# Second-norm operand splits redistributed between ScalarE and VectorE, paired LoRA merges on TensorE, and a token-tiled first up-projection

A Trainium2 kernel in raw Bass, reviewed for correctness before it was run.

## The reference

~~~python
import numpy as np
import jax
import jax.numpy as jnp
def _softmax(x, axis=-1):
    return jax.nn.softmax(x, axis=axis)
def _gelu(x):
    return jax.nn.gelu(x, approximate=True)
def _silu(x):
    return jax.nn.silu(x)
def _sigmoid(x):
    return jax.nn.sigmoid(x)
def _layernorm(x, axis=-1, eps=1e-05):
    m = jnp.mean(x, axis=axis, keepdims=True)
    v = jnp.var(x, axis=axis, keepdims=True)
    return (x - m) / jnp.sqrt(v + eps)
def _scatter_add(tgt, idx, src, axis=0):
    return tgt.at[idx].add(src)
def _segment_sum(src, seg, n):
    return jax.ops.segment_sum(src, seg, n)
kernel_name = 'mk_adaln_d1_jaxref_r8_2db6c0'
def setup_inputs(seed: int=0):
    np.random.seed(seed)
    _w = jnp.asarray
    def _L0_attn_setup():
        import jax, jax.numpy as jnp
        import numpy as np
        BH = 32
        BW = 32
        key = jax.random.key(seed)
        k1, k2, k3, k4 = jax.random.split(key, 4)
        B, S, K, N = (2, 256, 512, 512)
        data = jax.random.normal(k1, (B, S, K), dtype=jnp.float32)
        weight = jax.random.normal(k2, (N, K), dtype=jnp.float32) * 0.02
        bias = jax.random.normal(k3, (N,), dtype=jnp.float32) * 0.02
        Nb, Kb = (N // BH, K // BW)
        block_on = jax.random.uniform(k4, (Nb, Kb)) < 0.3
        mask = jnp.repeat(jnp.repeat(block_on, BH, axis=0), BW, axis=1).astype(jnp.int32)
        return {'data': data, 'mask': mask, 'weight': weight, 'bias': bias}
    _L0_attn_in = _L0_attn_setup()
    def _L0_ffn_setup():
        import jax, jax.numpy as jnp
        import numpy as np
        DIM = 512
        HID = 1376
        R = 16
        SCALING = 32.0 / 16.0
        def _lora_linear(x, w, a, b):
            base = jnp.einsum('bsd,od->bso', x, w)
            low = jnp.einsum('bsr,or->bso', jnp.einsum('bsd,rd->bsr', x, a), b)
            return base + low * SCALING
        key = jax.random.key(seed)
        ks = jax.random.split(key, 10)
        s_in = 1.0 / np.sqrt(DIM)
        s_hid = 1.0 / np.sqrt(HID)
        return {'x': jax.random.normal(ks[0], (4, 256, DIM), jnp.float32), 'w1': jax.random.normal(ks[1], (HID, DIM), jnp.float32) * s_in, 'w3': jax.random.normal(ks[2], (HID, DIM), jnp.float32) * s_in, 'w2': jax.random.normal(ks[3], (DIM, HID), jnp.float32) * s_hid, 'lora_A1': jax.random.normal(ks[4], (R, DIM), jnp.float32) * s_in, 'lora_B1': jax.random.normal(ks[5], (HID, R), jnp.float32) * 0.02, 'lora_A3': jax.random.normal(ks[6], (R, DIM), jnp.float32) * s_in, 'lora_B3': jax.random.normal(ks[7], (HID, R), jnp.float32) * 0.02, 'lora_A2': jax.random.normal(ks[8], (R, HID), jnp.float32) * s_hid, 'lora_B2': jax.random.normal(ks[9], (DIM, R), jnp.float32) * 0.02}
    _L0_ffn_in = _L0_ffn_setup()
    _L0_c = _w((lambda *s: np.random.randn(*s).astype(np.float32) * 0.05)(2, 512))
    _L0_wmod = _w((lambda *s: np.random.randn(*s).astype(np.float32) * 0.05)(512, 6 * 512) * 512 ** (-0.5))
    _d = {'L0_attn_data': _L0_attn_in['data'], 'L0_attn_mask': _L0_attn_in['mask'], 'L0_attn_weight': _L0_attn_in['weight'], 'L0_attn_bias': _L0_attn_in['bias'], 'L0_ffn_w1': _L0_ffn_in['w1'], 'L0_ffn_w3': _L0_ffn_in['w3'], 'L0_ffn_w2': _L0_ffn_in['w2'], 'L0_ffn_lora_A1': _L0_ffn_in['lora_A1'], 'L0_ffn_lora_B1': _L0_ffn_in['lora_B1'], 'L0_ffn_lora_A3': _L0_ffn_in['lora_A3'], 'L0_ffn_lora_B3': _L0_ffn_in['lora_B3'], 'L0_ffn_lora_A2': _L0_ffn_in['lora_A2'], 'L0_ffn_lora_B2': _L0_ffn_in['lora_B2'], 'L0_c': _L0_c, 'L0_wmod': _L0_wmod}
    _x0 = _d['L0_attn_data']
    _d['L0_attn_data'] = jax.random.normal(jax.random.fold_in(jax.random.key(seed), 1), (2, 512, 512), dtype=_x0.dtype)
    del _x0
    return _d
def reference(L0_attn_data, L0_attn_mask, L0_attn_weight, L0_attn_bias, L0_ffn_w1, L0_ffn_w3, L0_ffn_w2, L0_ffn_lora_A1, L0_ffn_lora_B1, L0_ffn_lora_A3, L0_ffn_lora_B3, L0_ffn_lora_A2, L0_ffn_lora_B2, L0_c, L0_wmod):
    def _L0_attn_ref(data, mask, weight, bias):
        import jax, jax.numpy as jnp
        import numpy as np
        BH = 32
        BW = 32
        N, K = weight.shape
        Nb, Kb = (N // BH, K // BW)
        bm = mask.reshape(Nb, BH, Kb, BW).sum(axis=(1, 3)) > 0
        wb = weight.reshape(Nb, BH, Kb, BW) * bm[:, None, :, None].astype(weight.dtype)
        w = wb.reshape(N, K)
        out = jnp.einsum('bsk,nk->bsn', data, w) + bias
        return out
    def _L0_ffn_ref(x, w1, w3, w2, lora_A1, lora_B1, lora_A3, lora_B3, lora_A2, lora_B2):
        import jax, jax.numpy as jnp
        import numpy as np
        DIM = 512
        HID = 1376
        R = 16
        SCALING = 32.0 / 16.0
        def _lora_linear(x, w, a, b):
            base = jnp.einsum('bsd,od->bso', x, w)
            low = jnp.einsum('bsr,or->bso', jnp.einsum('bsd,rd->bsr', x, a), b)
            return base + low * SCALING
        h1 = _lora_linear(x, w1, lora_A1, lora_B1)
        h3 = _lora_linear(x, w3, lora_A3, lora_B3)
        g = jax.nn.silu(h1) * h3
        return _lora_linear(g, w2, lora_A2, lora_B2)
    x = L0_attn_data
    mod = (_silu(L0_c) @ L0_wmod).reshape(L0_c.shape[0], 6, 1, -1)
    sa, ca, ga, sb, cb, gb = (mod[:, 0], mod[:, 1], mod[:, 2], mod[:, 3], mod[:, 4], mod[:, 5])
    ga = (2 * (ga >= 0) - 1) * jnp.maximum(jnp.abs(ga), 0.25)
    gb = (2 * (gb >= 0) - 1) * jnp.maximum(jnp.abs(gb), 0.25)
    h = _layernorm(x, axis=-1) * (1 + ca) + sa
    x = x + ga * _L0_attn_ref(h, L0_attn_mask, L0_attn_weight, L0_attn_bias)
    h = _layernorm(x, axis=-1) * (1 + cb) + sb
    x = x + gb * _L0_ffn_ref(h, L0_ffn_w1, L0_ffn_w3, L0_ffn_w2, L0_ffn_lora_A1, L0_ffn_lora_B1, L0_ffn_lora_A3, L0_ffn_lora_B3, L0_ffn_lora_A2, L0_ffn_lora_B2)
    return x
_drawn_inputs = setup_inputs
def setup_inputs(seed=0):
    import zlib
    import numpy as np
    out = dict(_drawn_inputs(seed))
    spreads = {}
    factors = {'L0_attn_bias': 8.0}
    for name, (base, spread) in spreads.items():
        noise = np.random.default_rng([zlib.crc32(name.encode()), seed]).standard_normal(out[name].shape)
        drawn = base * np.exp(spread * noise) if base else spread * noise
        out[name] = jnp.asarray(drawn.astype(out[name].dtype))
    for name, factor in factors.items():
        out[name] = (out[name] * factor).astype(out[name].dtype)
    return out
~~~

## The kernel before

This version passed the check below.

~~~python
from contextlib import ExitStack
import numpy as np
import concourse.bass as bass
from concourse import mybir
P = 128
ALU = mybir.AluOpType
ACT = mybir.ActivationFunctionType
AX = mybir.AxisListType
F32 = mybir.dt.float32
F32R = mybir.dt.float32r
I32 = mybir.dt.int32
B, S, D, HID, R = 2, 512, 512, 1376, 16
BLOCK = 32
SCALING = 32.0 / 16.0
EPS = 1e-05
GATE_MIN = 0.25
KT = D // P
T = S // P
TILES = B * T
NORMS = 2 * TILES
HT = -(-HID // P)
WIDTH = [min(P, HID - j * P) for j in range(HT)]
NB = D // BLOCK
SLOTS = 5
WORK = 4
EARLY_TILES = 2
RANKS = 4 * R
SHIFT_A, SCALE_A, GATE_A, SHIFT_F, SCALE_F, GATE_F = range(6)
QUAD = 32
BOTH = 0
MOD_PASSES = [[(SHIFT_A, BOTH), (SCALE_A, BOTH)],
              [(GATE_A, 1), (GATE_A, 2)],
              [(SHIFT_F, BOTH), (SCALE_F, BOTH), (GATE_F, 1), (GATE_F, 2)]]
A2_COLS = -(-HT // 2) * P
LORA_B2, LORA_B13, LORA_A13, LORA_A2 = 0, D, D + HID, D + HID + D
LORA_COLS = LORA_A2 + A2_COLS
LORA_EARLY = 2
LORA_CUTS = [(LORA_B2, LORA_B13 + P), (LORA_A13, LORA_A2 + P), (LORA_B13 + P, LORA_A13), (LORA_A2 + P, LORA_COLS)]
BLOCK_ONES, KEEP_B, KEEP_A, KEEP_BIAS = 0, P, P + 1, P + 2
CONST_COLS = P + 3
MERGES = [("merge", r) for r in range(3 * HT)]
STEP_TURNS = {1: (8,), 2: (9,), 3: (10,), 4: (11,), 6: (12, 13), 7: (14,), 8: (15,)}
STEP_ATTN = {2: 4, 3: 5, 4: 6, 5: 7}
STEP_MOMENTS = {0: (8,), 1: (9, 10), 2: (11, 12), 3: (13,), 4: (14,), 5: (15,)}
STEP_GATES_READ = 7
MAKER = {"h": {5: "dve", 7: "dve"}, "high": {5: "dve", 7: "dve"}, "low": {n: "dve" for n in (1, 2, 3, 6, 7)}}
POOL_ADDS = {"x1": (0, 1, 2), "x2": (T, T + 2)}
def side_jobs():
    jobs = [("mod", 0), ("mask", 0), ("cols", 0), ("mod", 1), *MERGES[0:2], ("cols", 1), MERGES[2]]
    for s in range(HT):
        jobs += MERGES[3 * (s + 1):3 * (s + 2)]
        jobs += [("norm", n) for n in STEP_TURNS.get(s, ())]
        if s in STEP_ATTN:
            jobs.append(("attn", STEP_ATTN[s]))
    return jobs
SIDE_JOBS = side_jobs()
SIDE = {job: n for n, job in enumerate(SIDE_JOBS)}
def build(nc, x, mask, weight, bias, ffn, lora, c, wmod, identity, consts, out):
    x_rows = x.rearrange("(b p t) d -> b p t d", b=B, p=P)
    out_rows = out.rearrange("b (p t) d -> b p t d", p=P)
    wmod_rows = wmod.rearrange("(k p) n -> p k n", p=P)
    with ExitStack() as ctx:
        def sb(name, shape, dt=F32, at=ctx):
            return at.enter_context(nc.sbuf_tensor(name, shape, dt))
        def sem(name):
            return ctx.enter_context(nc.semaphore(name))
        xt = sb("xt", [P, B, T, D])
        ht_hi = [sb(f"ht_hi{b}", [P, KT, S], F32R) for b in range(B)]
        ht_lo = [sb(f"ht_lo{b}", [P, KT, S], F32R) for b in range(B)]
        work = sb("work", [P, WORK, D])
        raw = sb("raw", [P, SLOTS, D])
        g = sb("g", [P, S])
        g_hi = [sb(f"g_hi{n}", [P, S], F32R) for n in range(2)]
        g_lo = [sb(f"g_lo{n}", [P, S], F32R) for n in range(2)]
        gate_row = sb("gate_row", [P, B, D])
        parts = sb("parts", [P, LORA_COLS], F32R)
        shift = sb("shift", [P, 2, KT, B])
        one_plus = sb("one_plus", [P, 2, KT, B])
        stats = sb("stats", [P, 2, 6])
        moments = sb("moments", [P, NORMS, 2])
        var_eps = sb("var_eps", [P, NORMS])
        rstd = sb("rstd", [P, NORMS])
        minus_half = sb("minus_half", [P, 1])
        def weight_tiles(js, at):
            for j in js:
                for n in range(2):
                    up_hi[n].append(sb(f"w{n}_hi{j}", [P, KT, WIDTH[j]], F32R, at))
                    up_lo[n].append(sb(f"w{n}_lo{j}", [P, KT, WIDTH[j]], F32R, at))
                down_hi.append(sb(f"w2_hi{j}", [P, D], F32R, at))
                down_lo.append(sb(f"w2_lo{j}", [P, D], F32R, at))
        up_hi, up_lo, down_hi, down_lo = [[], []], [[], []], [], []
        weight_tiles(range(EARLY_TILES), ctx)
        with ExitStack() as early:
            mask_sb = sb("mask_sb", [P, KT, D], I32, at=early)
            wa = sb("wa", [P, KT, D], at=early)
            wmod_sb = sb("wmod_sb", [P, KT, 6 * D], at=early)
            lora_raw = sb("lora_raw", [P, LORA_COLS], at=early)
            const = sb("const", [P, CONST_COLS], at=early)
            mask_part = sb("mask_part", [P, KT * NB], at=early)
            block_on = sb("block_on", [P, KT * NB], at=early)
            ct = sb("ct", [P, KT, B], at=early)
            silu_c = sb("silu_c", [P, KT, 1 + B, QUAD], at=early)
            mod_rows = sb("mod_rows", [2 * QUAD, D], at=early)
            bias_raw = sb("bias_raw", [2, D], at=early)
            wa_hi = [sb(f"wa_hi{k}", [P, D], F32R, at=early) for k in range(KT)]
            wa_lo = [sb(f"wa_lo{k}", [P, D], F32R, at=early) for k in range(KT)]
            gates = sb("gates", [P, D], at=early)
            ident = sb("ident", [P, P], at=early)
            bias_parts = sb("bias_parts", [2, D], F32R, at=early)
            ones = sb("ones", [2, P], F32R, at=early)
        weight_tiles(range(EARLY_TILES, HT), ctx)
        acc = [ctx.enter_context(nc.psum_tensor(f"acc{t}", [P, D], F32)) for t in range(T)]
        up_a = ctx.enter_context(nc.psum_tensor("up_a", [P, S], F32))
        up_b = ctx.enter_context(nc.psum_tensor("up_b", [P, S], F32))
        side = [ctx.enter_context(nc.psum_tensor(f"side{n}", [P, 512], F32)) for n in range(2)]
        c_loaded = sem("c_loaded")
        const_loaded = sem("const_loaded")
        ident_loaded = sem("ident_loaded")
        bias_loaded = sem("bias_loaded")
        mask_loaded = sem("mask_loaded")
        lora_loaded = [sem(f"lora_loaded{n}") for n in range(len(LORA_CUTS))]
        silu_c_ready = sem("silu_c_ready")
        bias_high_ready = sem("bias_high_ready")
        bias_ready = sem("bias_ready")
        ones_ready = sem("ones_ready")
        parts_high_ready = sem("parts_high_ready")
        parts_kept = sem("parts_kept")
        parts_ready = sem("parts_ready")
        mask_summed = sem("mask_summed")
        mask_out = sem("mask_out")
        block_on_ready = sem("block_on_ready")
        wa_masked = sem("wa_masked")
        wa_high_ready = sem("wa_high_ready")
        wa_ready = sem("wa_ready")
        mod_out = sem("mod_out")
        gates_ready = sem("gates_ready")
        cols_ready = sem("cols_ready")
        cols_out = sem("cols_out")
        gate_abs_ready = sem("gate_abs_ready")
        mod_rows_ready = sem("mod_rows_ready")
        silu_c_cleared = sem("silu_c_cleared")
        gate_sign_ready = sem("gate_sign_ready")
        gate_row_ready = sem("gate_row_ready")
        stats_ready = sem("stats_ready")
        moments_ready = sem("moments_ready")
        exponent_ready = sem("exponent_ready")
        variance_ready = sem("variance_ready")
        rstd_ready = sem("rstd_ready")
        normed = sem("normed")
        turned = sem("turned")
        made = {(what, maker): sem(f"{what}_ready_{maker}" if maker else f"{what}_ready")
                for what in MAKER for maker in ["", *sorted(set(MAKER[what].values()))]}
        attn_out = sem("attn_out")
        attn_gated = sem("attn_gated")
        merge_out = sem("merge_out")
        merged = sem("merged")
        w_high_ready = sem("w_high_ready")
        w_ready = sem("w_ready")
        h1_out = sem("h1_out")
        silu_ready = sem("silu_ready")
        h3_out = sem("h3_out")
        g_ready = sem("g_ready")
        g_high_ready = sem("g_high_ready")
        g_low_ready = sem("g_low_ready")
        down_out = sem("down_out")
        down_gated = sem("down_gated")
        rows_added = {(x, maker): sem(f"{x}_ready_{maker}") for x in POOL_ADDS for maker in ("pool", "dve")}
        stored = sem("stored")
        x_loaded = [sem(f"x_loaded{b}") for b in range(B)]
        wmod_a_loaded = [sem(f"wmod_a_loaded{k}") for k in range(KT)]
        wmod_gate_loaded = sem("wmod_gate_loaded")
        wmod_f_loaded = [sem(f"wmod_f_loaded{k}") for k in range(KT)]
        wa_loaded = [sem(f"wa_loaded{k}") for k in range(KT)]
        raw_loaded = [sem(f"raw_loaded{n}") for n in range(SLOTS)]
        side_read = {"mask": block_on_ready, "cols": cols_ready, "attn": attn_gated,
                     "merge": merged}
        def f32(ap):
            return ap.bitcast(F32)
        def weight_parts(r):
            j, n = divmod(r, 3)
            if n < 2:
                src = raw[:, r % SLOTS, 0:KT * WIDTH[j]].rearrange("p (k n) -> p k n", k=KT)
                return src, up_hi[n][j][:], up_lo[n][j][:]
            return raw[0:WIDTH[j], r % SLOTS], down_hi[j][0:WIDTH[j]], down_lo[j][0:WIDTH[j]]
        def tile_of(n):
            return n // TILES, n % T, n // T % 2
        def done(what, n):
            makers = MAKER[what]
            maker = makers.get(n, "")
            return made[what, maker], sum(makers.get(m, "") == maker for m in range(n + 1))
        def added(x, n):
            by_pool = sum(m in POOL_ADDS[x] for m in range(n + 1))
            if n in POOL_ADDS[x]:
                return rows_added[x, "pool"], by_pool
            return rows_added[x, "dve"], n + 1 - by_pool
        def mod_bank(n):
            return up_b if n == 2 else side[SIDE[("mod", n)] % 2]
        block = ctx.enter_context(nc.Block())
        @block.sync
        def _(sp):
            sp.dma_start(xt[:, 0], x_rows[0]).then_inc(x_loaded[0], 16)
            sp.dma_start(mask_sb[:], mask).then_inc(mask_loaded, 16)
            for k in range(KT):
                sp.dma_start(wmod_sb[:, k, 0:GATE_A * D], wmod_rows[:, k, 0:GATE_A * D]).then_inc(wmod_a_loaded[k], 16)
            gate_cols = slice(GATE_A * D, SHIFT_F * D)
            sp.dma_start(wmod_sb[:, :, gate_cols], wmod_rows[:, :, gate_cols]).then_inc(wmod_gate_loaded, 16)
            for k in range(KT):
                sp.dma_start(wa[:, k], weight[:, k]).then_inc(wa_loaded[k], 16)
            def load_lora(n):
                lo, hi = LORA_CUTS[n]
                sp.dma_start(lora_raw[:, lo:hi], lora[:, lo:hi]).then_inc(lora_loaded[n], 16)
            for n in range(LORA_EARLY):
                load_lora(n)
            for k in range(KT):
                sp.dma_start(wmod_sb[:, k, SHIFT_F * D:], wmod_rows[:, k, SHIFT_F * D:]).then_inc(wmod_f_loaded[k], 16)
            for r in range(3 * HT):
                if r == 3:
                    for n in range(LORA_EARLY, len(LORA_CUTS)):
                        load_lora(n)
                elif r == 5:
                    sp.dma_start(xt[:, 1], x_rows[1]).then_inc(x_loaded[1], 16)
                if r >= SLOTS:
                    sp.wait_ge(w_ready, r - SLOTS + 1)
                sp.dma_start(raw[:, r % SLOTS], ffn[r]).then_inc(raw_loaded[r % SLOTS], 16)
            for n in range(TILES):
                sp.wait_ge(*added("x2", n))
                sp.dma_start(out_rows[n // T, :, n % T], xt[:, n // T, n % T]).then_inc(stored, 16)
            sp.wait_ge(stored, 16 * TILES)
        @block.gpsimd
        def _(pool):
            nc.gpsimd.memset(silu_c[:], 0.0).then_inc(silu_c_cleared, 1)
            nc.gpsimd.memset(minus_half[:], -0.5).then_inc(exponent_ready, 1)
            pool.wait_ge(exponent_ready, 1)
            def root(i):
                pool.wait_ge(moments_ready, i + 1)
                nc.gpsimd.tensor_scalar(var_eps[:, i:i + 1], moments[:, i, 1:2], EPS, None,
                                        ALU.add).then_inc(variance_ready, 1)
                pool.wait_ge(variance_ready, i + 1)
                nc.gpsimd.tensor_tensor(rstd[:, i:i + 1], var_eps[:, i:i + 1], minus_half[:],
                                        ALU.pow).then_inc(rstd_ready, 1)
            def low(n):
                b, t, _ = tile_of(n)
                pool.wait_ge(*done("high", n))
                nc.gpsimd.tensor_tensor(
                    ht_lo[b][:, :, t * P:(t + 1) * P], work[:, n % WORK].rearrange("p (k s) -> p k s", k=KT),
                    f32(ht_hi[b][:, :, t * P:(t + 1) * P]), ALU.subtract).then_inc(made["low", ""], 1)
            def gate_rows(n, roots, lows):
                pool.wait_ge(gates_ready, n // B + 1)
                pool.wait_ge(rstd_ready, roots)
                pool.wait_ge(made["low", ""], lows)
                if n >= B:
                    pool.wait_ge(attn_gated, T * (n - B + 1))
                nc.gpsimd.partition_broadcast(gate_row[:, n % B], gates[n * QUAD:n * QUAD + 1]
                                              ).then_inc(gate_row_ready, 1)
                pool.wait_ge(gate_row_ready, n + 1)
            def add_rows(x, n, gated):
                b, t = divmod(n, T)
                pool.wait_ge(gated, n + 1)
                nc.gpsimd.tensor_tensor(xt[:, b, t], work[:, t], xt[:, b, t], ALU.add
                                        ).then_inc(rows_added[x, "pool"], 1)
            for i in range(T):
                root(i)
            low(0)
            gate_rows(0, 4, 1)
            add_rows("x1", 0, attn_gated)
            add_rows("x1", 1, attn_gated)
            root(4)
            root(5)
            add_rows("x1", 2, attn_gated)
            root(6)
            root(7)
            gate_rows(1, 8, 1)
            low(4)
            low(5)
            gate_rows(2, 8, 3)
            root(8)
            root(9)
            low(8)
            root(10)
            low(9)
            root(11)
            root(12)
            low(10)
            root(13)
            low(11)
            root(14)
            root(15)
            gate_rows(3, NORMS, 7)
            for i in range(12, NORMS):
                low(i)
            for n in POOL_ADDS["x2"]:
                add_rows("x2", n, down_gated)
        @block.scalar
        def _(act):
            act.dma_start(ident[:], identity).then_inc(ident_loaded, 16)
            act.dma_start(ct[:], c).then_inc(c_loaded, 16)
            act.dma_start(const[:], consts).then_inc(const_loaded, 16)
            act.dma_start(bias_raw[:], bias).then_inc(bias_loaded, 16)
            act.wait_ge(c_loaded, 16)
            act.wait_ge(silu_c_cleared, 1)
            nc.scalar.activation(silu_c[:, :, BOTH, 0:B], ct[:], ACT.Silu).then_inc(silu_c_ready, 1)
            nc.scalar.activation(silu_c[:, :, 1:1 + B, 0], ct[:], ACT.Silu).then_inc(silu_c_ready, 1)
            act.wait_ge(bias_loaded, 16)
            nc.scalar.activation(bias_parts[:], bias_raw[:], ACT.Copy).then_inc(bias_high_ready, 1)
            def modulation(n):
                act.wait_ge(mod_out, 2 * n + 1)
                if n:
                    act.wait_ge(cols_out, n)
                nc.scalar.activation(mod_rows[:], mod_bank(2 * n)[0:2 * QUAD], ACT.Copy
                                     ).then_inc(mod_rows_ready, 1)
            def modulate(i):
                b, t, second = tile_of(i)
                act.wait_ge(turned, i + 1)
                act.wait_ge(cols_ready, second + 1)
                src = side[SIDE[("norm", i)] % 2] if i >= TILES else acc[i % T]
                for k in range(KT):
                    last = nc.scalar.activation(
                        work[:, i % WORK, k * P:(k + 1) * P], src[:, k * P:(k + 1) * P], ACT.Identity,
                        bias=shift[:, second, k, b:b + 1], scale=one_plus[:, second, k, b:b + 1])
                last.then_inc(made["h", ""], 1)
            def high(i):
                b, t, second = tile_of(i)
                act.wait_ge(*done("h", i))
                if second:
                    act.wait_ge(attn_out, T * (b + 1))
                nc.scalar.activation(ht_hi[b][:, :, t * P:(t + 1) * P],
                                     work[:, i % WORK].rearrange("p (k s) -> p k s", k=KT),
                                     ACT.Copy).then_inc(made["high", ""], 1)
            def weight_high(r):
                act.wait_ge(merged, r + 1)
                src, dst, _ = weight_parts(r)
                nc.scalar.activation(dst, src, ACT.Copy).then_inc(w_high_ready, 1)
            def gate_abs(n):
                rows = slice(n * 2 * QUAD, (n + 1) * 2 * QUAD)
                act.wait_ge(mod_out, n + 2)
                nc.scalar.activation(g[rows], mod_bank(n + 1)[rows], ACT.Abs, scale=2.0
                                     ).then_inc(gate_abs_ready, 1)
            def lora_high(n):
                lo, hi = LORA_CUTS[n]
                act.wait_ge(lora_loaded[n], 16)
                nc.scalar.activation(parts[:, lo:hi], lora_raw[:, lo:hi], ACT.Copy).then_inc(parts_high_ready, 1)
            def masked_weight_high(k):
                act.wait_ge(wa_masked, k + 1)
                nc.scalar.activation(wa_hi[k][:], wa[:, k], ACT.Copy).then_inc(wa_high_ready, 1)
            modulation(0)
            modulate(0)
            high(0)
            for k in range(KT):
                masked_weight_high(k)
            gate_abs(0)
            modulate(1)
            high(1)
            lora_high(0)
            modulate(2)
            high(2)
            lora_high(1)
            modulate(3)
            high(3)
            weight_high(0)
            modulation(1)
            gate_abs(1)
            modulate(4)
            high(4)
            modulate(6)
            high(6)
            weight_high(1)
            lora_high(2)
            lora_high(3)
            weight_high(2)
            for s in range(B * HT):
                w = WIDTH[s % HT]
                more = s + 1 < HT
                act.wait_ge(h1_out, s + 1)
                if s:
                    act.wait_ge(g_low_ready, s)
                else:
                    act.wait_ge(gates_ready, 2)
                nc.scalar.activation(g[0:w], up_a[0:w], ACT.Silu).then_inc(silu_ready, 1)
                if more:
                    weight_high(3 * (s + 1))
                act.wait_ge(g_ready, s + 1)
                nc.scalar.activation(g_hi[s % 2][0:w], g[0:w], ACT.Copy).then_inc(g_high_ready, 1)
                if more:
                    weight_high(3 * (s + 1) + 1)
                    weight_high(3 * (s + 1) + 2)
                for n in STEP_TURNS.get(s, ()):
                    modulate(n)
                    high(n)
        @block.vector
        def _(dve):
            def moment(i):
                b, t, second = tile_of(i)
                if second:
                    dve.wait_ge(*added("x1", T * b + t))
                else:
                    dve.wait_ge(x_loaded[b], 16)
                if i >= 2:
                    dve.wait_ge(moments_ready, i - 1)
                nc.vector.bn_stats(stats[:, i % 2], xt[:, b, t]).then_inc(stats_ready, 1)
                dve.wait_ge(stats_ready, i + 1)
                nc.vector.bn_aggr(moments[:, i], stats[:, i % 2]).then_inc(moments_ready, 1)
            def norm(i):
                b, t, _ = tile_of(i)
                dve.wait_ge(rstd_ready, i + 1)
                if i >= WORK:
                    dve.wait_ge(*done("low", i - WORK))
                nc.vector.tensor_scalar(work[:, i % WORK], xt[:, b, t], moments[:, i, 0:1], rstd[:, i:i + 1],
                                        ALU.subtract, ALU.mult).then_inc(normed, 1)
            def modulate(n):
                b, _, second = tile_of(n)
                dve.wait_ge(cols_ready, second + 1)
                dve.wait_ge(turned, n + 1)
                src = side[SIDE[("norm", n)] % 2] if n >= TILES else acc[n % T]
                for k in range(KT):
                    last = nc.vector.tensor_scalar(
                        work[:, n % WORK, k * P:(k + 1) * P], src[:, k * P:(k + 1) * P],
                        one_plus[:, second, k, b:b + 1], shift[:, second, k, b:b + 1], ALU.mult, ALU.add)
                last.then_inc(made["h", "dve"], 1)
            def high(n):
                b, t, second = tile_of(n)
                dve.wait_ge(*done("h", n))
                if second:
                    dve.wait_ge(attn_out, T * (b + 1))
                nc.vector.tensor_copy(ht_hi[b][:, :, t * P:(t + 1) * P],
                                      work[:, n % WORK].rearrange("p (k s) -> p k s", k=KT)
                                      ).then_inc(made["high", "dve"], 1)
            def low(n):
                b, t, _ = tile_of(n)
                dve.wait_ge(*done("high", n))
                nc.vector.tensor_tensor(
                    ht_lo[b][:, :, t * P:(t + 1) * P], work[:, n % WORK].rearrange("p (k s) -> p k s", k=KT),
                    f32(ht_hi[b][:, :, t * P:(t + 1) * P]), ALU.subtract).then_inc(made["low", "dve"], 1)
            def columns(n):
                dve.wait_ge(cols_out, n + 1)
                src = side[SIDE[("cols", n)] % 2][:, 0:KT * 2 * QUAD].rearrange("p (k g b) -> p k g b", k=KT, g=2)
                nc.vector.tensor_copy(shift[:, n], src[:, :, 0, 0:B])
                nc.vector.tensor_scalar(one_plus[:, n], src[:, :, 1, 0:B], 1.0, None, ALU.add
                                        ).then_inc(cols_ready, 1)
            def attn_end(a):
                b, t = divmod(a, T)
                dve.wait_ge(attn_out, a + 1)
                dve.wait_ge(gate_row_ready, b + 1)
                src = side[SIDE[("attn", a)] % 2] if a >= T else acc[a]
                nc.vector.tensor_tensor(work[:, t], src[:], gate_row[:, b], ALU.mult).then_inc(attn_gated, 1)
                if a in POOL_ADDS["x1"]:
                    return
                dve.wait_ge(attn_gated, a + 1)
                nc.vector.tensor_tensor(xt[:, b, t], work[:, t], xt[:, b, t], ALU.add
                                        ).then_inc(rows_added["x1", "dve"], 1)
            def merge(r):
                src, _, _ = weight_parts(r)
                rows = WIDTH[r // 3] if r % 3 == 2 else P
                cols = D if r % 3 == 2 else KT * WIDTH[r // 3]
                dve.wait_ge(raw_loaded[r % SLOTS], 16 * (r // SLOTS + 1))
                dve.wait_ge(merge_out, r + 1)
                w = raw[0:rows, r % SLOTS, 0:cols]
                nc.vector.scalar_tensor_tensor(w, side[SIDE[("merge", r)] % 2][0:rows, 0:cols], SCALING, w,
                                               ALU.mult, ALU.add).then_inc(merged, 1)
            def weight_low(r):
                src, high, low = weight_parts(r)
                dve.wait_ge(w_high_ready, r + 1)
                nc.vector.tensor_tensor(low, src, f32(high), ALU.subtract).then_inc(w_ready, 1)
            def down_end(n):
                b, t = divmod(n, T)
                dve.wait_ge(down_out, n + 1)
                dve.wait_ge(gate_row_ready, B + b + 1)
                if b:
                    dve.wait_ge(*added("x2", n - T))
                nc.vector.tensor_tensor(work[:, t], acc[t][:], gate_row[:, b], ALU.mult).then_inc(down_gated, 1)
                if n in POOL_ADDS["x2"]:
                    return
                dve.wait_ge(down_gated, n + 1)
                nc.vector.tensor_tensor(xt[:, b, t], work[:, t], xt[:, b, t], ALU.add
                                        ).then_inc(rows_added["x2", "dve"], 1)
            moment(0)
            moment(1)
            norm(0)
            moment(2)
            norm(1)
            moment(3)
            norm(2)
            norm(3)
            dve.wait_ge(const_loaded, 16)
            nc.vector.tensor_scalar(ones[:], const[0:2, 0:P], 0.0, 1.0, ALU.mult, ALU.add).then_inc(ones_ready, 1)
            dve.wait_ge(bias_high_ready, 1)
            nc.vector.scalar_tensor_tensor(bias_parts[:], f32(bias_parts[:]), const[0:2, KEEP_BIAS:KEEP_BIAS + 1],
                                           bias_raw[:], ALU.mult, ALU.add).then_inc(bias_ready, 1)
            dve.wait_ge(mask_loaded, 16)
            nc.vector.tensor_reduce(mask_part[:], mask_sb[:].rearrange("p k (n c) -> p (k n) c", c=BLOCK),
                                    AX.X, ALU.add).then_inc(mask_summed, 1)
            dve.wait_ge(mask_out, 1)
            nc.vector.tensor_scalar(block_on[:], side[SIDE[("mask", 0)] % 2][:, 0:KT * NB], 0.0, None,
                                    ALU.is_gt).then_inc(block_on_ready, 1)
            columns(0)
            dve.wait_ge(block_on_ready, 1)
            def mask_weight(k):
                dve.wait_ge(wa_loaded[k], 16)
                blocks = wa[:, k].rearrange("p (n c) -> p n c", c=BLOCK)
                nc.vector.tensor_tensor(blocks, blocks,
                                        block_on[:, k * NB:(k + 1) * NB].unsqueeze(2).broadcast_to([P, NB, BLOCK]),
                                        ALU.mult).then_inc(wa_masked, 1)
            for k in range(KT):
                mask_weight(k)
            for k in range(KT):
                dve.wait_ge(wa_high_ready, k + 1)
                nc.vector.tensor_tensor(wa_lo[k][:], wa[:, k], f32(wa_hi[k][:]), ALU.subtract).then_inc(wa_ready, 1)
            def gates_of(n):
                rows = slice(n * 2 * QUAD, (n + 1) * 2 * QUAD)
                dve.wait_ge(gate_abs_ready, n + 1)
                nc.vector.tensor_scalar(gates[rows], mod_bank(n + 1)[rows], 0.0, -0.5,
                                        ALU.is_ge, ALU.add).then_inc(gate_sign_ready, 1)
                dve.wait_ge(gate_sign_ready, n + 1)
                nc.vector.scalar_tensor_tensor(gates[rows], g[rows], 2 * GATE_MIN, gates[rows], ALU.max, ALU.mult
                                               ).then_inc(gates_ready, 1)
            def lora_part(n):
                lo, hi = LORA_CUTS[n]
                keep = KEEP_A if n % 2 else KEEP_B
                dve.wait_ge(parts_high_ready, n + 1)
                nc.vector.scalar_tensor_tensor(parts[:, lo:hi], f32(parts[:, lo:hi]), const[:, keep:keep + 1],
                                               lora_raw[:, lo:hi], ALU.mult, ALU.add).then_inc(parts_ready, 1)
            gates_of(0)
            low(1)
            attn_end(0)
            lora_part(0)
            low(2)
            attn_end(1)
            moment(4)
            lora_part(1)
            low(3)
            norm(4)
            moment(5)
            attn_end(2)
            norm(5)
            attn_end(3)
            moment(6)
            merge(0)
            norm(6)
            moment(7)
            weight_low(0)
            norm(7)
            columns(1)
            modulate(5)
            modulate(7)
            high(5)
            high(7)
            merge(1)
            low(6)
            low(7)
            weight_low(1)
            gates_of(1)
            lora_part(2)
            lora_part(3)
            merge(2)
            for s in range(B * HT):
                w = WIDTH[s % HT]
                more = s + 1 < HT
                if s == STEP_GATES_READ:
                    dve.wait_ge(gate_row_ready, 2 * B)
                if s + 1 <= HT:
                    weight_low(3 * (s + 1) - 1)
                if more:
                    merge(3 * (s + 1))
                    weight_low(3 * (s + 1))
                dve.wait_ge(silu_ready, s + 1)
                dve.wait_ge(h3_out, s + 1)
                nc.vector.tensor_tensor(g[0:w], up_b[0:w], g[0:w], ALU.mult).then_inc(g_ready, 1)
                if more:
                    merge(3 * (s + 1) + 1)
                    merge(3 * (s + 1) + 2)
                dve.wait_ge(g_high_ready, s + 1)
                nc.vector.tensor_tensor(g_lo[s % 2][0:w], g[0:w], f32(g_hi[s % 2][0:w]),
                                        ALU.subtract).then_inc(g_low_ready, 1)
                if more:
                    weight_low(3 * (s + 1) + 1)
                if s in STEP_ATTN:
                    attn_end(STEP_ATTN[s])
                for n in STEP_MOMENTS.get(s, ()):
                    moment(n)
                for n in STEP_TURNS.get(s + 1, ()):
                    norm(n)
                if s == HT:
                    for n in range(T):
                        down_end(n)
            for n in range(T, TILES):
                down_end(n)
        @block.tensor
        def _(pe):
            def free_side(job):
                n = SIDE[job]
                if n >= 2:
                    kind, index = SIDE_JOBS[n - 2]
                    if kind == "norm":
                        pe.wait_ge(*done("h", index))
                    elif kind == "mod":
                        pe.wait_ge(*((gates_ready, 1) if index else (mod_rows_ready, 1)))
                    else:
                        pe.wait_ge(side_read[kind], index + 1)
                return side[n % 2]
            def turn(i):
                dst = free_side(("norm", i)) if i >= TILES else acc[i % T]
                pe.wait_ge(normed, i + 1)
                for k in range(KT):
                    last = nc.tensor.transpose(dst[:, k * P:(k + 1) * P], work[:, i % WORK, k * P:(k + 1) * P],
                                               ident[:])
                last.then_inc(turned, 1)
            def modulation(n):
                dst = up_b if n == 2 else free_side(("mod", n))
                for k in range(KT):
                    if n != 1:
                        pe.wait_ge((wmod_f_loaded if n else wmod_a_loaded)[k], 16)
                    elif k == 0:
                        pe.wait_ge(wmod_gate_loaded, 16)
                    for q, (vector, variant) in enumerate(MOD_PASSES[n]):
                        last = nc.tensor.matmul(dst[q * QUAD:(q + 1) * QUAD], silu_c[:, k, variant],
                                                wmod_sb[:, k, vector * D:(vector + 1) * D],
                                                start=(k == 0), stop=(k == KT - 1))
                last.then_inc(mod_out, 1)
            def columns(n):
                dst = free_side(("cols", n))
                pe.wait_ge(mod_rows_ready, n + 1)
                for k in range(KT):
                    last = nc.tensor.transpose(dst[:, k * 2 * QUAD:(k + 1) * 2 * QUAD],
                                               mod_rows[:, k * P:(k + 1) * P], ident[0:2 * QUAD, 0:2 * QUAD])
                last.then_inc(cols_out, 1)
            def attention(a):
                b, t = divmod(a, T)
                dst = free_side(("attn", a)) if a >= T else acc[a]
                pe.wait_ge(*done("high", TILES * b + t))
                nc.tensor.matmul(dst[:], ones[:], bias_parts[:], start=True, stop=False)
                passes = [(ht_hi, wa_hi), (ht_hi, wa_lo), (ht_lo, wa_hi)]
                for n, (h, wa_part) in enumerate(passes):
                    if n == 2:
                        pe.wait_ge(*done("low", TILES * b + t))
                    for k in range(KT):
                        if a == 0 and n < 2:
                            pe.wait_ge((wa_high_ready, wa_ready)[n], k + 1)
                        last = nc.tensor.matmul(dst[:], h[b][:, k, t * P:(t + 1) * P], wa_part[k][:], start=False,
                                                stop=(n == 2 and k == KT - 1))
                last.then_inc(attn_out, 1)
            def merge(r):
                j, n = divmod(r, 3)
                w = WIDTH[j]
                dst = free_side(("merge", r))
                if n < 2:
                    rows = slice(n * RANKS, (n + 1) * RANKS)
                    for k in range(KT):
                        last = nc.tensor.matmul(dst[:, k * w:(k + 1) * w],
                                                parts[rows, LORA_A13 + k * P:LORA_A13 + (k + 1) * P],
                                                parts[rows, LORA_B13 + j * P:LORA_B13 + j * P + w],
                                                start=True, stop=True)
                else:
                    rows = slice((j % 2) * RANKS, (j % 2 + 1) * RANKS)
                    at = LORA_A2 + (j // 2) * P
                    last = nc.tensor.matmul(dst[0:w], parts[rows, at:at + w], parts[rows, LORA_B2:LORA_B2 + D],
                                            start=True, stop=True)
                last.then_inc(merge_out, 1)
            def up(s, n, dst, signal):
                b, j = divmod(s, HT)
                w = WIDTH[j]
                pe.wait_ge(w_high_ready, 3 * j + n + 1)
                for m, (weight, h) in enumerate([(up_hi, ht_hi), (up_lo, ht_hi), (up_hi, ht_lo)]):
                    if m == 1:
                        pe.wait_ge(w_ready, 3 * j + n + 1)
                    elif m == 2 and s == 0:
                        pe.wait_ge(*done("low", 5))
                        pe.wait_ge(*done("low", 7))
                    for k in range(KT):
                        last = nc.tensor.matmul(dst[0:w], weight[n][j][:, k], h[b][:, k],
                                                start=(m == 0 and k == 0), stop=(m == 2 and k == KT - 1))
                last.then_inc(signal, 1)
            def down(s, t):
                b, j = divmod(s, HT)
                w = WIDTH[j]
                pe.wait_ge(g_low_ready, s + 1)
                pe.wait_ge(w_ready, 3 * j + 3)
                if j == 0:
                    pe.wait_ge(*((down_gated, t + 1) if b else (attn_gated, t + 1)))
                hi, lo = (h[s % 2][0:w, t * P:(t + 1) * P] for h in (g_hi, g_lo))
                nc.tensor.matmul(acc[t][:], hi, down_hi[j][0:w], start=(j == 0), stop=False)
                nc.tensor.matmul(acc[t][:], hi, down_lo[j][0:w], start=False, stop=False)
                last = nc.tensor.matmul(acc[t][:], lo, down_hi[j][0:w], start=False, stop=(j == HT - 1))
                if j == HT - 1:
                    last.then_inc(down_out, 1)
            pe.wait_ge(ident_loaded, 16)
            for i in range(T):
                turn(i)
            pe.wait_ge(silu_c_ready, 2)
            modulation(0)
            pe.wait_ge(const_loaded, 16)
            pe.wait_ge(mask_summed, 1)
            nc.tensor.matmul(free_side(("mask", 0))[:, 0:KT * NB], const[:, BLOCK_ONES:BLOCK_ONES + P], mask_part[:],
                             start=True, stop=True).then_inc(mask_out, 1)
            columns(0)
            modulation(1)
            pe.wait_ge(ones_ready, 1)
            pe.wait_ge(bias_ready, 1)
            attention(0)
            attention(1)
            attention(2)
            attention(3)
            pe.wait_ge(parts_ready, LORA_EARLY)
            merge(0)
            merge(1)
            modulation(2)
            turn(4)
            turn(5)
            columns(1)
            turn(6)
            turn(7)
            pe.wait_ge(*done("high", 6))
            pe.wait_ge(*done("high", 7))
            for s in range(B * HT):
                more = s + 1 < HT
                if s == HT:
                    pe.wait_ge(*done("low", NORMS - 1))
                if s:
                    pe.wait_ge(silu_ready, s)
                up(s, 0, up_a, h1_out)
                if s == 0:
                    merge(2)
                    pe.wait_ge(parts_ready, 3)
                if more:
                    merge(3 * (s + 1))
                pe.wait_ge(*((g_ready, s) if s else (gates_ready, 2)))
                up(s, 1, up_b, h3_out)
                if more:
                    merge(3 * (s + 1) + 1)
                for t in range(T):
                    if s:
                        down(s - 1, t)
                    if t == 1 and more:
                        if s == 0:
                            pe.wait_ge(parts_ready, len(LORA_CUTS))
                        merge(3 * (s + 1) + 2)
                for n in STEP_TURNS.get(s, ()):
                    turn(n)
                if s in STEP_ATTN:
                    attention(STEP_ATTN[s])
            for t in range(T):
                down(B * HT - 1, t)
def launch_inputs(x, mask, weight, bias, w1, w3, w2, a1, b1, a3, b3, a2, b2, c, wmod):
    def by_feature(m):
        return m.reshape(KT, P, -1).transpose(1, 0, 2)
    ffn = np.zeros((3 * HT, P, D), np.float32)
    for j, w in enumerate(WIDTH):
        for n, up in enumerate((w1, w3)):
            ffn[3 * j + n, :, 0:KT * w] = by_feature(up[j * P:j * P + w].T).reshape(P, KT * w)
        ffn[3 * j + 2, 0:w] = w2[:, j * P:j * P + w].T
    def stack(rows):
        return np.tile(rows, (RANKS // R, 1))
    lora = np.zeros((P, LORA_COLS), np.float32)
    for n, (a, b) in enumerate(((a1, b1), (a3, b3))):
        rows = slice(n * RANKS, (n + 1) * RANKS)
        lora[rows, LORA_B13:LORA_B13 + HID] = stack(b.T)
        lora[rows, LORA_A13:LORA_A13 + D] = stack(a)
        lora[rows, LORA_B2:LORA_B2 + D] = stack(b2.T)
    for j, w in enumerate(WIDTH):
        at = LORA_A2 + (j // 2) * P
        lora[(j % 2) * RANKS:(j % 2 + 1) * RANKS, at:at + w] = stack(a2[:, j * P:j * P + w])
    p = np.arange(P)
    consts = np.zeros((P, CONST_COLS), np.float32)
    consts[:, BLOCK_ONES:BLOCK_ONES + P] = p[:, None] // BLOCK == p // BLOCK
    consts[:, KEEP_B] = -(p // (2 * R) % 2)
    consts[:, KEEP_A] = -(p // R % 2)
    consts[:, KEEP_BIAS] = -(p % 2)
    return {
        "x": x.reshape(B * S, D),
        "mask": by_feature(mask.T),
        "weight": by_feature(weight.T),
        "bias": np.tile(bias, (2, 1)),
        "ffn": ffn,
        "lora": lora,
        "c": by_feature(c.T),
        "wmod": wmod,
        "identity": np.eye(P, dtype=np.float32),
        "consts": consts,
    }
def kernel(L0_attn_data, L0_attn_mask, L0_attn_weight, L0_attn_bias, L0_ffn_w1, L0_ffn_w3, L0_ffn_w2,
           L0_ffn_lora_A1, L0_ffn_lora_B1, L0_ffn_lora_A3, L0_ffn_lora_B3, L0_ffn_lora_A2, L0_ffn_lora_B2,
           L0_c, L0_wmod):
    import concourse.bacc as bacc
    from concourse.bass_utils import run_bass_kernel_spmd
    given = (L0_attn_data, L0_attn_mask, L0_attn_weight, L0_attn_bias, L0_ffn_w1, L0_ffn_w3, L0_ffn_w2,
             L0_ffn_lora_A1, L0_ffn_lora_B1, L0_ffn_lora_A3, L0_ffn_lora_B3, L0_ffn_lora_A2, L0_ffn_lora_B2,
             L0_c, L0_wmod)
    nc = bacc.Bacc("TRN2", target_bir_lowering=False, num_devices=1, dynamic_dma_scratch_size=1024)
    arrays, args = {}, {}
    for name, a in launch_inputs(*(np.asarray(g) for g in given)).items():
        a = np.ascontiguousarray(a)
        arrays[f"in_{name}"] = a
        args[name] = nc.dram_tensor(f"in_{name}", a.shape, mybir.dt.from_np(a.dtype), kind="ExternalInput").ap()
    out = nc.dram_tensor("out", (B, S, D), F32, kind="ExternalOutput").ap()
    build(nc, out=out, **args)
    return run_bass_kernel_spmd(nc, [arrays], core_ids=[0]).results[0]["out"]
~~~

## The change

The change shortens the stretch between the attention half and the FFN loop. It moves the high-part rounding of tile 6 from ScalarE to VectorE and reorders VectorE's modulate and high calls, so that finished token tiles appear sooner. The first up-projection pass then starts on each 128-token tile as that tile becomes ready, in the order 1, 0, 3, 2, instead of waiting for all of them. The LoRA merges for w1 and w3 are issued alternately on two row halves of the array into the two side banks, so that they can overlap.

~~~diff
--- before.py
+++ after.py
@@ -42,9 +42,9 @@
 STEP_TURNS = {1: (8,), 2: (9,), 3: (10,), 4: (11,), 6: (12, 13), 7: (14,), 8: (15,)}
 STEP_ATTN = {2: 4, 3: 5, 4: 6, 5: 7}
 STEP_MOMENTS = {0: (8,), 1: (9, 10), 2: (11, 12), 3: (13,), 4: (14,), 5: (15,)}
 STEP_GATES_READ = 7
-MAKER = {"h": {5: "dve", 7: "dve"}, "high": {5: "dve", 7: "dve"}, "low": {n: "dve" for n in (1, 2, 3, 6, 7)}}
+MAKER = {"h": {5: "dve", 7: "dve"}, "high": {5: "dve", 6: "dve", 7: "dve"}, "low": {n: "dve" for n in (1, 2, 3, 6, 7)}}
 POOL_ADDS = {"x1": (0, 1, 2), "x2": (T, T + 2)}
 def side_jobs():
     jobs = [("mod", 0), ("mask", 0), ("cols", 0), ("mod", 1), *MERGES[0:2], ("cols", 1), MERGES[2]]
     for s in range(HT):
@@ -361,9 +361,8 @@
             gate_abs(1)
             modulate(4)
             high(4)
             modulate(6)
-            high(6)
             weight_high(1)
             lora_high(2)
             lora_high(3)
             weight_high(2)
@@ -539,12 +538,13 @@
             weight_low(0)
             norm(7)
             columns(1)
             modulate(5)
+            high(5)
             modulate(7)
-            high(5)
             high(7)
             merge(1)
+            high(6)
             low(6)
             low(7)
             weight_low(1)
             gates_of(1)
@@ -636,25 +636,27 @@
                             pe.wait_ge((wa_high_ready, wa_ready)[n], k + 1)
                         last = nc.tensor.matmul(dst[:], h[b][:, k, t * P:(t + 1) * P], wa_part[k][:], start=False,
                                                 stop=(n == 2 and k == KT - 1))
                 last.then_inc(attn_out, 1)
-            def merge(r):
-                j, n = divmod(r, 3)
+            def merge_up(j):
                 w = WIDTH[j]
-                dst = free_side(("merge", r))
-                if n < 2:
-                    rows = slice(n * RANKS, (n + 1) * RANKS)
-                    for k in range(KT):
-                        last = nc.tensor.matmul(dst[:, k * w:(k + 1) * w],
+                dst = [free_side(("merge", 3 * j + n)) for n in range(2)]
+                for k in range(KT):
+                    for n in range(2):
+                        rows = slice(n * RANKS, (n + 1) * RANKS)
+                        last = nc.tensor.matmul(dst[n][:, k * w:(k + 1) * w],
                                                 parts[rows, LORA_A13 + k * P:LORA_A13 + (k + 1) * P],
                                                 parts[rows, LORA_B13 + j * P:LORA_B13 + j * P + w],
                                                 start=True, stop=True)
-                else:
-                    rows = slice((j % 2) * RANKS, (j % 2 + 1) * RANKS)
-                    at = LORA_A2 + (j // 2) * P
-                    last = nc.tensor.matmul(dst[0:w], parts[rows, at:at + w], parts[rows, LORA_B2:LORA_B2 + D],
-                                            start=True, stop=True)
-                last.then_inc(merge_out, 1)
+                        if k == KT - 1:
+                            last.then_inc(merge_out, 1)
+            def merge_down(j):
+                w = WIDTH[j]
+                dst = free_side(("merge", 3 * j + 2))
+                rows = slice((j % 2) * RANKS, (j % 2 + 1) * RANKS)
+                at = LORA_A2 + (j // 2) * P
+                nc.tensor.matmul(dst[0:w], parts[rows, at:at + w], parts[rows, LORA_B2:LORA_B2 + D],
+                                 start=True, stop=True).then_inc(merge_out, 1)
             def up(s, n, dst, signal):
                 b, j = divmod(s, HT)
                 w = WIDTH[j]
                 pe.wait_ge(w_high_ready, 3 * j + n + 1)
@@ -663,11 +665,15 @@
                         pe.wait_ge(w_ready, 3 * j + n + 1)
                     elif m == 2 and s == 0:
                         pe.wait_ge(*done("low", 5))
                         pe.wait_ge(*done("low", 7))
-                    for k in range(KT):
-                        last = nc.tensor.matmul(dst[0:w], weight[n][j][:, k], h[b][:, k],
-                                                start=(m == 0 and k == 0), stop=(m == 2 and k == KT - 1))
+                    tiles = [slice(t * P, (t + 1) * P) for t in (1, 0, 3, 2)] if s == n == m == 0 else [slice(0, S)]
+                    for tokens in tiles:
+                        if len(tiles) > 1:
+                            pe.wait_ge(*done("high", TILES // 2 + tokens.start // P))
+                        for k in range(KT):
+                            last = nc.tensor.matmul(dst[0:w, tokens], weight[n][j][:, k], h[b][:, k, tokens],
+                                                    start=(m == 0 and k == 0 and tokens == tiles[0]), stop=(m == 2 and k == KT - 1))
                 last.then_inc(signal, 1)
             def down(s, t):
                 b, j = divmod(s, HT)
                 w = WIDTH[j]
@@ -698,41 +704,36 @@
             attention(1)
             attention(2)
             attention(3)
             pe.wait_ge(parts_ready, LORA_EARLY)
-            merge(0)
-            merge(1)
+            merge_up(0)
             modulation(2)
             turn(4)
             turn(5)
             columns(1)
             turn(6)
             turn(7)
-            pe.wait_ge(*done("high", 6))
-            pe.wait_ge(*done("high", 7))
             for s in range(B * HT):
                 more = s + 1 < HT
                 if s == HT:
                     pe.wait_ge(*done("low", NORMS - 1))
                 if s:
                     pe.wait_ge(silu_ready, s)
                 up(s, 0, up_a, h1_out)
                 if s == 0:
-                    merge(2)
+                    merge_down(0)
                     pe.wait_ge(parts_ready, 3)
                 if more:
-                    merge(3 * (s + 1))
+                    merge_up(s + 1)
                 pe.wait_ge(*((g_ready, s) if s else (gates_ready, 2)))
                 up(s, 1, up_b, h3_out)
-                if more:
-                    merge(3 * (s + 1) + 1)
                 for t in range(T):
                     if s:
                         down(s - 1, t)
                     if t == 1 and more:
                         if s == 0:
                             pe.wait_ge(parts_ready, len(LORA_CUTS))
-                        merge(3 * (s + 1) + 2)
+                        merge_down(s + 1)
                 for n in STEP_TURNS.get(s, ()):
                     turn(n)
                 if s in STEP_ATTN:
                     attention(STEP_ATTN[s])
~~~

## The check

The check is the build for the chip, then a run in the instruction-level simulator with its race detector on. The run must end, and the outputs must be finite and agree with the reference within bounds. The ways it can end:

A. it passes
B. a data race: two accesses to the same memory (SBUF, PSUM or DRAM) that nothing orders, a PSUM bank conflict among them
C. a semaphore race: a wait that different increments can meet, or an increment or clear that is not ordered with a wait and can change what the wait sees
D. deadlock or hang: instructions wait on each other for ever, whether the build finds the cycle, the simulator stops, or the run times out
E. NaN or inf turns up in an output or on the way
F. wrong values: finite, but they differ from the reference by more than the check allows
G. a read of memory that was never written or still holds another tile's data, or an access out of bounds
H. the build refuses the kernel: no space, an operand or instruction that the hardware rules do not allow, or a check of the builder such as low-precision accumulation
I. the chip stops the program with an error

## The review, before the run

**Counts behind `done("high", n)`.** This is the riskiest area. `done` returns a semaphore and `sum(makers.get(m, "") == maker for m in range(n + 1))`. That number is right only if each maker produces its tiles in ascending order.

With `"high": {5: "dve", 6: "dve", 7: "dve"}` the thresholds on `high_ready_dve` are 1 for tile 5, 2 for tile 6 and 3 for tile 7. VectorE now issues `high(5)`, `modulate(7)`, `high(7)`, `merge(1)`, `high(6)`, `low(6)`, `low(7)`. The value becomes 1 after `high(5)`, 2 after `high(7)` and 3 only after `high(6)`.

The consumers are:
- TensorE, in `up(0, 0, ...)`, waits in tile order 1, 0, 3, 2. The thresholds are dve 1, ScalarE 5, dve 3, dve 2. The wait of 3 for tile 3 already covers `high(6)`, so the weak wait of 2 for tile 2 does no harm.
- GpSimd `low(5)` waits for dve 1, and `high(5)` is the first increment. Safe.
- VectorE `low(7)` waits for 3. Safe.
- VectorE `low(6)` executes `dve.wait_ge(*done("high", n))`, which is a wait for 2. `high(7)` has already met it.

`low(6)` reads `f32(ht_hi[b][:, :, t * P:(t + 1) * P])` for b=0, t=2. The instruction directly before it, `high(6)`, writes exactly those bytes, and its completion is increment 3. No other wait lies between them.

Program order on VectorE does not close this. The Trainium skill's VectorE page ("VectorE: DVE Perf Modes") reports stale reads when two consecutive instructions have a read-after-write with no semaphore. The kernel respects this elsewhere: `dve.wait_ge(stats_ready, i + 1)`, `dve.wait_ge(gate_sign_ready, n + 1)` and `dve.wait_ge(moments_ready, i - 1)` are all waits of VectorE on itself. Before the change the VectorE order was 5, 7 with thresholds 1, 2, and tile 6 had ScalarE's own count, so every count matched.

**ScalarE counts.** `h_ready` counts 0, 1, 2, 3, 4, 6, so `high(6)` waits for 6, which is `modulate(6)`. `high_ready` now counts 0–4 and then 8 onward. The threshold for tile 8 is 6, which is the sixth ScalarE `high`. Safe.

**Paired merges.** Jobs 3j and 3j+1 are adjacent in `SIDE_JOBS`, so they use different side banks. `merge_up` makes both `free_side` waits before its first matmul. `merge_out` still rises in the order 3j, 3j+1, 3j+2.

The second wait now precedes `up(s, 1, ...)`, so a cycle was looked for:
- s=0: job 9 needs `merged` ≥ 3. VectorE reaches `merge(2)` without `h3_out`.
- s=1: `merged` ≥ 6 comes from VectorE's step 0.
- s=2: `h` of tile 8 comes from ScalarE's step 1.
- s=3 to 6: `attn_gated` 5 to 8 come from VectorE's previous step.
- s=7 to 9: `h` of tiles 13, 14 and 15 come from ScalarE's previous step.

None depends on the up-projection held behind it. The operand for j=1 is covered by `pe.wait_ge(parts_ready, 3)`. No deadlock.

**PSUM flags in the tiled pass.** Only the first matmul on columns 128:256 has `start`. The skill's PSUM page says that this clears the written bits over the whole bank in the quadrants written. The first matmul on each other column block therefore overwrites, and later ones add. The passes m=1 and m=2 cover all 512 columns with every bit set. Slice equality in `tokens == tiles[0]` works. For all other calls there is one tile and the old flags return.

**Reuse of `work` slot 2.** `norm(10)` waits for `low` of tile 6 at dve 4, and VectorE's lows run 1, 2, 3, 6, 7. Safe. `high(6)` keeps the `attn_out` wait before it overwrites `ht_hi`.

**Shapes and numerics.** The arithmetic, dtypes and tile sizes are those of the passing version. Nothing new is read unwritten.

The place that deserves the least trust is the wait in VectorE's `low(6)`, which a different tile's increment satisfies while the write it needs is unordered.

A 0.06, B 0.84, C 0.03, D 0.01, E 0.01, F 0.03, G 0.01, H 0.01, I 0.00

Forecast: B

## The result

The version failed with a data race.

~~~text
RaceCondition: Single-core race (core 0)
READ(ht_hi0) without proper synchronization with prior op WRITE(ht_hi0) which is DVE instruction #66, but this READ is only synchronized with DVE instructions through #64.
Prior Instruction I-748 : DVE TensorCopy wait:S[attn_out]>=4 out=[dt.float32r@ht_hi0_set+256:[[2048, 128], [512, 4], [1, 128]]] in=[dt.float32@work_set+1024:[[2048, 128], [1, 512]]]  update:S[high_ready_dve]++1
Current Instruction I-750 : DVE TensorTensor wait:S[high_ready_dve]>=2 out=[dt.float32r@ht_lo0_set+256:[[2048, 128], [512, 4], [1, 128]]] in=[dt.float32@work_set+1024:[[2048, 128], [1, 512]], dt.float32@ht_hi0_set+256:[[2048, 128], [512, 4], [1, 128]]] op=AluOpType.subtract  update:S[low_ready_dve]++1
~~~

## The repair

A later version passed the same check. Against the failing version:

~~~diff
--- before.py
+++ after.py
@@ -43,7 +43,7 @@
 STEP_ATTN = {2: 4, 3: 5, 4: 6, 5: 7}
 STEP_MOMENTS = {0: (8,), 1: (9, 10), 2: (11, 12), 3: (13,), 4: (14,), 5: (15,)}
 STEP_GATES_READ = 7
-MAKER = {"h": {5: "dve", 7: "dve"}, "high": {5: "dve", 6: "dve", 7: "dve"}, "low": {n: "dve" for n in (1, 2, 3, 6, 7)}}
+MAKER = {"h": {5: "dve", 7: "dve"}, "high": {5: "dve", 6: "dve"}, "low": {n: "dve" for n in (1, 2, 3, 6, 7)}}
 POOL_ADDS = {"x1": (0, 1, 2), "x2": (T, T + 2)}
 def side_jobs():
     jobs = [("mod", 0), ("mask", 0), ("cols", 0), ("mod", 1), *MERGES[0:2], ("cols", 1), MERGES[2]]
@@ -362,6 +362,7 @@
             modulate(4)
             high(4)
             modulate(6)
+            high(7)
             weight_high(1)
             lora_high(2)
             lora_high(3)
@@ -541,7 +542,6 @@
             modulate(5)
             high(5)
             modulate(7)
-            high(7)
             merge(1)
             high(6)
             low(6)
~~~

## Which parts matter

Each of these was run through the same check:

- only the part of the repair at lines 46 to 46 (from `MAKER = {"h": {5: "dve", 7: "dve"}, "high": {5: "dve", 6: "dve", 7: "d`) of the failing version: failed with a data race, as before
- only the part of the repair at lines 365 to 365 (from `weight_high(1)`) of the failing version: failed with a data race ("RaceCondition: Single-core race (core 0) / WRITE(ht_hi0) without proper synchronization with prior op WRITE(ht_hi0) which is Activation instruction #48, but this WRITE is only synchronized with Activation instructions through #37. / Prior Instruction I-357 : ACT Activation wait:S[attn_out]>=4 out=[dt.float32r@ht_hi0_set+384:[[2048, 128], [512, 4], [1, 128]]] in=[dt.float32@work_set+1536:[[2048, 128], [1, 512]], 0, 1, 0] func=ActivationFunctionType.Copy  update:S[high_ready]++1")
- only the part of the repair at lines 544 to 544 (from `high(7)`) of the failing version: deadlocked ("DeadlockException: Deadlock detected! / simulate(): machine quiescent with 36 timeline(s) still parked — deadlock: /   core 0 I-1344: parked on DeviceAcquire { device: Engine { engine: PE, component: WAIT_STAGE }, role: OTHER, parts: DeviceParts { mask: 65535, mode: 0 } }")
- the repair without its part at lines 46 to 46 (from `MAKER = {"h": {5: "dve", 7: "dve"}, "high": {5: "dve", 6: "dve", 7: "d`) of the failing version: deadlocked ("DeadlockException: Deadlock detected! / simulate(): machine quiescent with 36 timeline(s) still parked — deadlock: /   core 0 I-1347: parked on DeviceAcquire { device: Engine { engine: PE, component: WAIT_STAGE }, role: OTHER, parts: DeviceParts { mask: 65535, mode: 0 } }")
- the repair without its part at lines 365 to 365 (from `weight_high(1)`) of the failing version: deadlocked ("DeadlockException: Deadlock detected! / simulate(): machine quiescent with 36 timeline(s) still parked — deadlock: /   core 0 I-1344: parked on DeviceAcquire { device: Engine { engine: PE, component: WAIT_STAGE }, role: OTHER, parts: DeviceParts { mask: 65535, mode: 0 } }")
- the repair without its part at lines 544 to 544 (from `high(7)`) of the failing version: failed with a data race ("RaceCondition: Single-core race (core 0) / WRITE(ht_hi0) without proper synchronization with prior op WRITE(ht_hi0) which is Activation instruction #48, but this WRITE is only synchronized with Activation instructions through #37. / Prior Instruction I-357 : ACT Activation wait:S[attn_out]>=4 out=[dt.float32r@ht_hi0_set+384:[[2048, 128], [512, 4], [1, 128]]] in=[dt.float32@work_set+1536:[[2048, 128], [1, 512]], 0, 1, 0] func=ActivationFunctionType.Copy  update:S[high_ready]++1")

## Why

The fault is a count that one tile's increment meets on behalf of another.

The changed line `MAKER = {"h": {5: "dve", 7: "dve"}, "high": {5: "dve", 6: "dve", 7: "dve"}, ...}` gives all three tiles to one semaphore, `high_ready_dve`. For tile n, `done` returns `sum(makers.get(m, "") == maker for m in range(n + 1))`. That yields 1 for tile 5, 2 for tile 6 and 3 for tile 7. The numbers are right only if the maker issues its tiles in ascending order.

VectorE issues `high(5)`, `modulate(7)`, `high(7)`, `merge(1)`, `high(6)`, `low(6)`, `low(7)`. The count becomes 1 after `high(5)`, 2 after `high(7)` and 3 after `high(6)`. `low(6)` waits for 2, so `high(7)` releases it. The write it needs is increment 3, made by the instruction directly before it.

The tool's operands confirm this. I-748 writes `ht_hi0_set+256`, and 256 is t·P for t = 2, which is tile 6. It reads `work_set+1024`, which is slot 6 % 4 = 2 of 512 elements each. I-750 reads the same `ht_hi0` block under `wait:S[high_ready_dve]>=2`. In code order `high(7)`, `merge(1)` and `high(6)` are three successive VectorE instructions. If the message counts them one each, #64, #65 and #66 are those three, so "through #64" is the increment of `high(7)`.

The repair moves tile 7's rounding to ScalarE. VectorE then makes 5 and 6, and the second increment is `high(6)` itself, which is what `low(6)` waits for. ScalarE makes 0, 1, 2, 3, 4, 7, so tile 7's threshold of 6 on `high_ready` is its own increment. Both counters run in ascending tile order again. This cures the ordering and does not silence the checker.

The runs of parts show that all three parts are needed together:
- The `MAKER` line alone leaves `high(7)` on VectorE ahead of `high(6)`, still incrementing the same semaphore. The race is as before.
- The added ScalarE `high(7)`, while VectorE keeps its own, makes two engines write tile 7. The race is at `ht_hi0_set+384`, which is t = 3, with or without the `MAKER` edit.
- Removing VectorE's `high(7)` alone leaves tile 7 needing a count of 3 that only `high(5)` and `high(6)` feed. TensorE's tile-3 wait in `up(0, 0, ...)` and VectorE's `low(7)` both want 3, which never comes.
- Without the `MAKER` edit, ScalarE's `high(7)` increments `high_ready` while the waits still look for 3 on `high_ready_dve`. It deadlocks.
- Without the ScalarE call nobody makes tile 7. Its waits want `high_ready` at 6, and ScalarE stands at 5. ScalarE's next `high`, tile 8, lies behind `h1_out`, which TensorE signals only after its tile-3 wait.

TensorE's wait for tile 2 had the same weak threshold of 2, but its wait of 3 for tile 3 came first in program order.

The paired merges and the token-tiled pass are unchanged by the repair, so they did not cause the failure. The evidence does not settle whether keeping all three on VectorE, with `high(7)` issued after `high(6)`, would pass. By the counts it would restore the order; not run.

## On a chip

Possibly harmful: the VectorE page of the Trainium skill says that program order on VectorE does not make a read-after-write safe, and `low(6)` follows `high(6)` with no wait on its increment. The stale reads measured there on trn2 were of a `[P, 1]` operand and of the tail of a tile just written; `low(6)` reads the whole block, which is neither case. A stale `ht_hi` element would make `ht_lo` the wrong remainder, and so give finite wrong values. This exact pair of instructions was not run on a chip.

## The review in hindsight

The review was right in letter and in place. The deciding step was to write the VectorE issue order, 5, 7, 6, beside the thresholds that `done` computes, 1, 2, 3, and then to go through every consumer one by one. That separated the two waits of 2. TensorE's wait for tile 2 is covered by its earlier wait of 3, while VectorE's `low(6)` has nothing else between it and `high(6)`.

It also refused to let program order on one engine close the gap, citing both the skill page and the kernel's own waits of VectorE on itself. The tool's message names the same pair and the same wait value. Its choice of B over C also fits: the checker reported the unordered read of `ht_hi0`.

The failing run stopped at this race, so it does not itself test the review's other findings. The paired merges and the tiled first pass do stand unchanged in the later version that passed.

## What to carry to other kernels

When a wait's count is computed from an item's index, as with `done(what, n)`, check that each maker issues its items in that index order. Moving an item to another maker and reordering calls within one maker can each break this, so list issue order and thresholds side by side after either edit. Check every consumer separately: a stronger wait earlier on the same engine can hide the weak one in one place and leave it open in another. A reader directly behind its writer on the same VectorE still needs a wait that cannot be met before the writer's own increment.
